# A change to a kernel

A Trainium2 kernel in Tile for eight cores. Each change is traced through the code before it is run; then its result is given, and at the end why.

## The inputs

From the reference program:

~~~python
kernel_name = 'mk_adj_ffn_d1_adj_r2_a5049e'
~~~

The reference program's inputs, by name, type and shape, before any split over the cores:

~~~text
x: bfloat16 [10000, 128]
adj: bfloat16 [10000, 10000]
L0_gnn_item_feat: bfloat16 [10000, 128]
L0_gnn_W_item: bfloat16 [128, 128]
L0_gnn_b_item: bfloat16 [128]
L0_gnn_W_user: bfloat16 [128, 128]
L0_gnn_b_user: bfloat16 [128]
L0_ffn_gate_w: bfloat16 [128, 8]
L0_ffn_gate_b: bfloat16 [8]
L0_ffn_W1: bfloat16 [8, 128, 256]
L0_ffn_b1: bfloat16 [8, 256]
L0_ffn_W2: bfloat16 [8, 256, 128]
L0_ffn_b2: bfloat16 [8, 128]
~~~

## The kernel

This version passes the check below.

~~~python
from concourse import bass, mybir
from concourse.kernels.custom_comms.operand import get_peer_info
from concourse.libnrt import ArmIdentity, PhysicalAddress
BF = mybir.dt.bfloat16
F32 = mybir.dt.float32
U32 = mybir.dt.uint32
ALU = mybir.AluOpType
ACT = mybir.ActivationFunctionType
ET = mybir.EngineType
NBLK = 10
ROWS = 1250
QC = 2500
NB = 40
FS = 320
FO = 32
NCH = 4
CB = NB // NCH
RANKS = list(range(8))
GROUPS = [(0, 4), (4, 7), (7, 9), (9, 10)]
PHYS = {ArmIdentity(k, n=128).logical: k for k in range(128)}
def route(logical):
    return get_peer_info(PhysicalAddress.from_phys(PHYS[logical]), PhysicalAddress.from_phys(PHYS[logical - logical % 8]))
def input_shard_spec():
    ax = ("core_a", "core_b", "hbm")
    return {"x": (ax, None), "adj": (ax, None)}
def kernel(tc, ins, outs):
    nc = tc.nc
    adj, x, feat = ins["adj"], ins["x"], ins["L0_gnn_item_feat"]
    out = outs[0]
    with (
        tc.sbuf_pool(name="const", bufs=1) as cp,
        tc.sbuf_pool(name="tr", bufs=2) as tp,
        tc.sbuf_pool(name="work", bufs=3) as wp,
        tc.sbuf_pool(name="work2", bufs=2) as wp2,
        tc.psum_pool(name="pagg", bufs=2) as pagg,
        tc.psum_pool(name="pmisc", bufs=1) as pm,
        tc.psum_pool(name="ph", bufs=2) as ph,
    ):
        nat = [cp.tile([128, 4, 4, 640], BF, name=f"nat{i}") for i in range(3)]
        F = cp.tile([128, NB, FS], BF, name="F")
        xs = cp.tile([128, NBLK, 128], BF, name="xs")
        w1 = cp.tile([128, 8, 256], BF, name="w1")
        w2 = cp.tile([128, 8, 2, 128], BF, name="w2")
        outb = cp.tile([128, NBLK, 128], BF, name="outb")
        every = cp.tile([128, 8, NBLK, 128], BF, name="every")
        xnT = cp.tile([128, NBLK, 128], BF, name="xnT")
        mv1 = cp.tile([128, NBLK, 2], F32, name="mv1")
        rs1 = cp.tile([128, NBLK], F32, name="rs1")
        b1 = cp.tile([128, 2, 8], F32, name="b1")
        sa = [cp.tile([128, 131], BF, name=f"sa{i}") for i in range(2)]
        cwp = [cp.tile([128, 128], BF, name=f"cwp{i}") for i in range(2)]
        y = pm.tile([128, 4, 128], F32, name="y")
        bank = lambda name: pm.tile([128, 512], F32, name=name)
        W = lambda name, shape, dt=F32: wp.tile(shape, dt, name=name)
        def load_adj(blk, ch):
            n = nat[blk % 3]
            c0 = ch * CB * 64
            w = min(CB * 64, QC - c0)
            for g in range(4):
                col = g * QC + c0
                if blk < 9:
                    nc.sync.dma_start(
                        out=n[g * 32:g * 32 + 32, ch, :, :w],
                        in_=adj[:1152, col:col + w].rearrange("(r j b) c -> b j r c", j=32, b=9)[blk])
                else:
                    base = adj[1152:, col:col + w]
                    nc.sync.dma_start(
                        out=n[g * 32:g * 32 + 26, ch, :, :w],
                        in_=bass.AP(base.tensor, base.offset, [[10000, 26], [24 * 10000, 4], [1, w]]))
        def load_feat(ch):
            b0 = ch * CB
            b1_ = min(b0 + CB, NB - 1)
            for g in range(4):
                src = feat[g * QC:(g + 1) * QC, :]
                nc.sync.dma_start(
                    out=F[g * 32:g * 32 + 32, b0:b1_, FO:FO + 256],
                    in_=src[b0 * 64:b1_ * 64, :].rearrange("(b i q) c -> i b (q c)", i=32, q=2))
                if ch == NCH - 1:
                    nc.sync.dma_start(
                        out=F[g * 32:g * 32 + 2, NB - 1, FO:FO + 256],
                        in_=src[39 * 64:, :].rearrange("(i q) c -> i (q c)", q=2))
        def small(name, shape, src):
            t = cp.tile(shape, BF, name=name)
            nc.gpsimd.dma_start(out=t[:], in_=src)
            return t
        Ts, Ps = {}, {}
        def transpose_unit(blk, ch):
            if ch == 0:
                Ts[blk] = tp.tile([128, NB, 4, 32], U32, name="T")
            n = nat[blk % 3][:].bitcast(U32)
            nc.vector.transpose(
                out=Ts[blk][:, ch * CB:(ch + 1) * CB].rearrange("p b r j -> p r b j"),
                in_=n[:, ch, :, :].rearrange("p r (b i) -> p r b i", i=32))
        def stream_unit(blk, b0, n_):
            if b0 == 0:
                Ps[blk] = pagg.tile([128, 512], F32, name="P")
            Tb = Ts[blk][:].rearrange("p b r j -> p b (r j)").bitcast(BF).rearrange("p b (u q) -> p b u q", q=2)
            for b in range(b0, b0 + n_):
                for q in range(2):
                    nc.tensor.matmul(
                        Ps[blk][:, q:q + 129], lhsT=Tb[:, b, :, q], rhs=F[:, b, FO - 1 + q * 129:FO - 1 + q * 129 + 129],
                        start=(b == 0 and q == 0), stop=(b == NB - 1 and q == 1), skip_group_check=True)
        prologue = tc.manual_schedule(engines={ET.PE, ET.DVE, ET.Activation, ET.Pool, ET.SP})
        prologue.__enter__()
        nc.vector.memset(F[:, NB - 1, :], 0.0)
        nc.vector.memset(F[:, :, FO - 1:FO], 1.0)
        nc.vector.memset(F[:, :, FO + 256:FO + 257], 1.0)
        warm = cp.tile([1, 8], F32, name="warm")
        nc.vector.memset(warm[:], 0.0)
        nc.scalar.activation(out=warm[:], in_=warm[:], func=ACT.Gelu)
        wi_n = cp.tile([128, 128], BF, name="wi_n")
        wu_n = cp.tile([128, 128], BF, name="wu_n")
        for ch in range(NCH):
            load_adj(0, ch)
            load_feat(ch)
            if ch == 0:
                nc.sync.dma_start(out=xs[:, :9, :], in_=x[:1152, :].rearrange("(p b) c -> p b c", b=9))
            if ch == 1:
                nc.sync.dma_start(out=wi_n[:], in_=ins["L0_gnn_W_item"][:, :])
                nc.sync.dma_start(out=wu_n[:], in_=ins["L0_gnn_W_user"][:, :])
        ones = cp.tile([128, 128], F32, name="ones")
        nc.vector.memset(ones[:], 1.0)
        nc.vector.memset(xs[:, 9, :], 0.0)
        wi_p = cp.tile([128, 2, 128], BF, name="wi_p")
        nc.vector.memset(wi_p[:], 0.0)
        gb8 = cp.tile([128, 8], BF, name="gb8")
        nc.vector.memset(gb8[:], 0.0)
        b2 = cp.tile([128, 128], BF, name="b2")
        nc.vector.memset(b2[:], 0.0)
        b1n = cp.tile([128, 256], BF, name="b1n")
        nc.vector.memset(b1n[:], 0.0)
        mhalf = cp.tile([128, NBLK], F32, name="mhalf")
        nc.vector.memset(mhalf[:], -0.5)
        nc.gpsimd.memset(nat[0][:, 3, :, QC - 1920:], 0.0)
        ident = cp.tile([128, 128], F32, name="ident")
        nc.gpsimd.affine_select(out=ident[:], in_=ones[:], pattern=[[-1, 128]], base=0,
                                channel_multiplier=1, compare_op=ALU.is_equal, fill=0.0)
        identb = cp.tile([128, 128], BF, name="identb")
        nc.scalar.copy(out=identb[:], in_=ident[:])
        row = lambda e: identb[:, e:e + 1].broadcast_to([128, 128])
        for r in range(4):
            nc.gpsimd.dma_start(out=xs[r * 32:r * 32 + 26, 9, :], in_=x[1152 + r * 24:1152 + r * 24 + 26, :])
        nc.gpsimd.dma_start(out=b1n[0:8, :], in_=ins["L0_ffn_b1"][:, :])
        nc.gpsimd.dma_start(out=wi_p[:, 0, 0:1], in_=ins["L0_gnn_b_item"][:, None])
        nc.gpsimd.dma_start(out=wi_p[:, 1, 126:127], in_=ins["L0_gnn_b_item"][:, None])
        nc.gpsimd.dma_start(out=wi_p[:, 1, 127:128], in_=ins["L0_gnn_b_user"][:, None])
        nc.gpsimd.dma_start(out=gb8[0:1, :], in_=ins["L0_ffn_gate_b"][None, :])
        gw_b = small("gw_b", [128, 8], ins["L0_ffn_gate_w"][:, :])
        nc.gpsimd.dma_start(out=b2[0:8, :], in_=ins["L0_ffn_b2"][:, :])
        for t in sa:
            nc.gpsimd.memset(t[:, 130:131], 1.0)
        for t in cwp:
            nc.gpsimd.memset(t[:], 0.0)
        for i in (1, 2):
            nc.gpsimd.memset(nat[i][:, 3, :, QC - 1920:], 0.0)
        wiT = cp.tile([128, 2, 128], BF, name="wiT")
        wuT = cp.tile([128, 128], BF, name="wuT")
        gw = cp.tile([128, 8], F32, name="gw")
        iota = cp.tile([128, 8], F32, name="iota")
        for ch in range(NCH):
            load_adj(1, ch)
        nc.sync.dma_start(out=w1[:], in_=ins["L0_ffn_W1"][:, :, :].rearrange("e d h -> d e h"))
        for ch in range(NCH):
            load_adj(2, ch)
        nc.sync.dma_start(out=w2[:], in_=ins["L0_ffn_W2"][:, :, :].rearrange("e (p k) d -> p e k d", k=2))
        def ln_stats(b0, b1_):
            for blk in range(b0, b1_):
                st = wp.tile([128, 6], F32, name="st1")
                nc.vector.bn_stats(out=st[:], in_=xs[:, blk, :])
                nc.vector.bn_aggr(out=mv1[:, blk, :], in_=st[:])
        def ln_x():
            for blk in range(NBLK):
                nc.vector.tensor_scalar(out=outb[:, blk, :], in0=xs[:, blk, :], scalar1=mv1[:, blk, 0:1],
                                        scalar2=rs1[:, blk:blk + 1], op0=ALU.subtract, op1=ALU.mult)
        def ln_xT(b0, b1_):
            ptb = bank("C")[:].bitcast(BF)
            for blk in range(b0, b1_):
                nc.tensor.transpose(ptb[:, (blk - b0) * 128:(blk - b0 + 1) * 128], outb[:, blk, :], identb[:])
            nc.scalar.copy(out=xnT[:, b0:b1_, :], in_=ptb[:, :(b1_ - b0) * 128])
        def setup_weights():
            ptb = bank("A")[:].bitcast(BF)
            nc.scalar.copy(out=wi_p[:, 0, 1:128], in_=wi_n[:, 0:127])
            nc.scalar.copy(out=wi_p[:, 1, 125:126], in_=wi_n[:, 127:128])
            for k in range(2):
                nc.tensor.transpose(ptb[:, k * 128:k * 128 + 128], wi_p[:, k, :], identb[:])
            nc.tensor.transpose(ptb[:, 256:384], wu_n[:], identb[:])
            for k in range(2):
                nc.tensor.transpose(ptb[:, 384 + 128 * k:512 + 128 * k], b1nv[:, k, :], identb[:])
            nc.scalar.copy(out=wiT[:].rearrange("p k c -> p (k c)"), in_=ptb[:, 0:256])
            nc.scalar.copy(out=wuT[:], in_=ptb[:, 256:384])
            nc.scalar.copy(out=b1[:], in_=ptb[:, 384:640].rearrange("p (k e) -> p k e", k=2)[:, :, 0:8])
            nc.scalar.mul(out=gb8[:], in_=gb8[:], mul=0.5)
            nc.scalar.mul(out=gw[:], in_=gw_b[:], mul=0.5)
        def rstd_x():
            nc.gpsimd.tensor_scalar(out=rs1[:], in0=mv1[:, :, 1], scalar1=1e-5, scalar2=None, op0=ALU.add)
            nc.gpsimd.tensor_tensor(out=rs1[:], in0=rs1[:], in1=mhalf[:], op=ALU.pow)
            for e in range(8):
                nc.gpsimd.memset(iota[:, e:e + 1], float(e))
        def prologue_step(g):
            if g == 0:
                ln_x()
            if g == 2:
                setup_weights()
            if g in (5, 6, 7):
                ln_xT((g - 5) * 4, min((g - 4) * 4, NBLK))
        b1nv = b1n[:].rearrange("e (p k) -> e k p", k=2)
        transpose_unit(0, 0)
        ln_stats(0, 8)
        transpose_unit(0, 1)
        ln_stats(8, 10)
        rstd_x()
        load_adj(3, 0)
        load_adj(3, 1)
        prologue.__exit__(None, None, None)
        w1v = w1[:].rearrange("d e (p k) -> d e k p", k=2)
        class Post:
            def __init__(self, blk):
                self.blk = blk
            def sums_out(self):
                nc.scalar.copy(out=sa[self.blk % 2][:, 0:130], in_=Ps[self.blk][:, 0:130])
            def sums_T(self):
                ptb = bank("A")[:].bitcast(BF)
                nc.tensor.transpose(ptb[:, 0:128], sa[self.blk % 2][:, 0:128], identb[:])
                nc.tensor.transpose(ptb[:, 128:256], sa[self.blk % 2][:, 3:131], identb[:])
                self.aT = W("aT", [128, 2, 128], BF)
                nc.scalar.copy(out=self.aT[:].rearrange("p k c -> p (k c)"), in_=ptb[:, 0:256])
            def gnn(self):
                self.p2 = bank("A")
                p2 = self.p2[:, 0:128]
                nc.tensor.matmul(p2, lhsT=xnT[:, self.blk, :], rhs=wuT[:], start=True, stop=False)
                for k in range(2):
                    nc.tensor.matmul(p2, lhsT=self.aT[:, k, :], rhs=wiT[:, k, :], start=False, stop=(k == 1))
            def resid(self):
                self.x1 = W("x1", [128, 128])
                nc.vector.scalar_tensor_tensor(out=self.x1[:], in0=self.p2[:, 0:128], scalar=0.0, in1=xs[:, self.blk, :],
                                               op0=ALU.max, op1=ALU.add)
            def stats(self):
                self.st = W("st", [128, 6])
                nc.vector.bn_stats(out=self.st[:], in_=self.x1[:])
            def aggr(self):
                self.mv = W("mv", [128, 2])
                nc.vector.bn_aggr(out=self.mv[:], in_=self.st[:])
            def rstd(self):
                self.rs = W("rs", [128, 1])
                nc.gpsimd.tensor_scalar(out=self.rs[:], in0=self.mv[:, 1:2], scalar1=1e-5, scalar2=None, op0=ALU.add)
                nc.gpsimd.tensor_tensor(out=self.rs[:], in0=self.rs[:], in1=mhalf[:, 0:1], op=ALU.pow)
            def norm(self):
                nm = W("nm", [128, 1])
                nc.gpsimd.tensor_scalar(out=nm[:], in0=self.mv[:, 0:1], scalar1=self.rs[:], scalar2=-1.0, op0=ALU.mult, op1=ALU.mult)
                self.xn = W("xn", [128, 128])
                nc.scalar.activation(out=self.xn[:], in_=self.x1[:], func=ACT.Identity, bias=nm[:], scale=self.rs[:])
            def norm_dve(self):
                self.xn = W("xn", [128, 128])
                nc.vector.tensor_scalar(out=self.xn[:], in0=self.x1[:], scalar1=self.mv[:, 0:1], scalar2=self.rs[:],
                                        op0=ALU.subtract, op1=ALU.mult)
            def norm_T(self, fast=False):
                p3 = bank("A")
                nc.tensor.transpose(p3[:, 0:128], self.xn[:], ident[:])
                self.nT = W("nT", [128, 128])
                self.nTb = W("nTb", [128, 128], BF)
                if fast:
                    nc.vector.tensor_copy(out=self.nTb[:], in_=p3[:, 0:128])
                    nc.scalar.copy(out=self.nT[:], in_=p3[:, 0:128])
                else:
                    nc.scalar.copy(out=self.nT[:], in_=p3[:, 0:128])
                    nc.gpsimd.tensor_copy(out=self.nTb[:], in_=self.nT[:])
            def gate(self):
                self.p4 = bank("B")
                nc.tensor.matmul(self.p4[:, 0:8], lhsT=row(0), rhs=gb8[:], start=True, stop=False)
                nc.tensor.matmul(self.p4[:, 0:8], lhsT=self.nT[:], rhs=gw[:], start=False, stop=True)
            def top(self):
                self.mx = W("mx", [128, 8])
                nc.vector.max(out=self.mx[:], in_=self.p4[:, 0:8])
            def top_i(self):
                self.ix = W("ix", [128, 8], U32)
                nc.vector.max_index(out=self.ix[:], in_max=self.mx[:], in_values=self.p4[:, 0:8])
            def tanh(self):
                self.th = W("th", [128, 8])
                nc.scalar.activation(out=self.th[:], in_=self.p4[:, 0:8], func=ACT.Tanh, scale=-1.0, bias=self.mx[:, 0:1])
            def mask(self, eng=None):
                eng = eng or nc.gpsimd
                ixf = W("ixf", [128, 2])
                eng.tensor_copy(out=ixf[:], in_=self.ix[:, 0:2])
                m0 = W("m0", [128, 8])
                eng.tensor_scalar(out=m0[:], in0=iota[:], scalar1=ixf[:, 0:1], scalar2=None, op0=ALU.is_equal)
                self.m = W("m1", [128, 8])
                eng.tensor_scalar(out=self.m[:], in0=iota[:], scalar1=ixf[:, 1:2], scalar2=None, op0=ALU.is_equal)
                eng.tensor_add(out=self.m[:], in0=self.m[:], in1=m0[:])
            def den(self):
                self.de = W("de", [128, 8])
                nc.vector.tensor_scalar(out=self.de[:], in0=self.th[:], scalar1=1.0, scalar2=None, op0=ALU.add)
            def den_r(self):
                nc.vector.reciprocal(out=self.de[:], in_=self.de[:])
            def exps(self):
                self.sm = W("sm", [128, 1])
                self.ex = W("ex", [128, 8])
                nc.vector.scalar_tensor_tensor(out=self.ex[:], in0=self.th[:], scalar=1.0, in1=self.de[:],
                                               op0=ALU.subtract, op1=ALU.mult, accum_out=self.sm[:])
            def sum_r(self):
                nc.vector.reciprocal(out=self.sm[:], in_=self.sm[:])
            def weights(self):
                self.cw = W("cw", [128, 8])
                nc.vector.scalar_tensor_tensor(out=self.cw[:], in0=self.ex[:], scalar=self.sm[:], in1=self.m[:],
                                               op0=ALU.mult, op1=ALU.mult)
            def weights_b(self, eng=None):
                (eng or nc.gpsimd).tensor_copy(out=cwp[self.blk % 2][:, 0:8], in_=self.cw[:])
            def weights_T(self, fast=False):
                ptb = bank("C")[:].bitcast(BF)
                nc.tensor.transpose(ptb[:, 0:128], cwp[self.blk % 2][:], identb[:])
                self.cT = W("cT", [128, 128], BF)
                if fast:
                    nc.vector.tensor_copy(out=self.cT[:], in_=ptb[:, 0:128])
                else:
                    nc.scalar.copy(out=self.cT[:], in_=ptb[:, 0:128])
            def bias2(self):
                self.p6 = bank("C")
                nc.tensor.matmul(self.p6[:, 0:128], lhsT=self.cT[:], rhs=b2[:], start=True, stop=True)
            def resid2(self):
                self.w = W("w", [128, 128])
                nc.vector.tensor_add(out=self.w[:], in0=self.p6[:, 0:128], in1=self.x1[:])
            def ffn1(self, e):
                if e == 0:
                    self.h1 = wp2.tile([128, 16, 128], BF, name="h1")
                hp = ph.tile([128, 4, 128], F32, name="hp")
                for k in range(2):
                    nc.tensor.matmul(hp[:, k, :], lhsT=w1v[:, e, k, :], rhs=self.nTb[:], start=True, stop=True)
                for k in range(2):
                    nc.scalar.activation(out=self.h1[:, 2 * e + k, :], in_=hp[:, k, :], func=ACT.Gelu, bias=b1[:, k, e:e + 1])
            def ffn1_bias(self, c4):
                hp = ph.tile([128, 4, 128], F32, name="hp")
                for k in range(4):
                    nc.tensor.matmul(hp[:, k, :], lhsT=b1nv[:, k % 2, :], rhs=row(c4 * 2 + k // 2),
                                     start=(k == 0), stop=False, skip_group_check=True)
                return hp
            def ffn1_pair(self, c4, hp):
                if c4 == 0:
                    self.h1 = wp2.tile([128, 16, 128], BF, name="h1")
                for k in range(4):
                    nc.tensor.matmul(hp[:, k, :], lhsT=w1v[:, c4 * 2 + k // 2, k % 2, :], rhs=self.nTb[:],
                                     start=False, stop=True, skip_group_check=True)
                nc.scalar.activation(out=self.h1[:, c4 * 4:c4 * 4 + 4, :], in_=hp[:], func=ACT.Gelu)
            def ffn2(self, e, yt=None):
                yt = yt or y
                for k in range(2):
                    nc.tensor.matmul(yt[:, e % 4, :], lhsT=self.h1[:, 2 * e + k, :], rhs=w2[:, e, k, :], start=(k == 0), stop=(k == 1))
            def scale(self, e):
                self.z = wp2.tile([128, 128], F32, name=f"z{e % 4}")
                nc.scalar.activation(out=self.z[:], in_=y[:, e % 4, :], func=ACT.Identity, scale=self.cw[:, e:e + 1])
                self.zs = getattr(self, "zs", []) + [self.z]
            def add(self, e):
                nc.gpsimd.tensor_add(out=self.zs[e][:], in0=self.zs[e][:], in1=self.zs[e - 1][:])
            def finish(self):
                nc.gpsimd.tensor_add(out=outb[:, self.blk, :], in0=self.zs[7][:], in1=self.w[:])
            def acc(self, e, yt=None):
                o = outb[:, self.blk, :] if e == 7 else self.w[:]
                nc.vector.scalar_tensor_tensor(out=o, in0=(yt or y)[:, e % 4, :], scalar=self.cw[:, e:e + 1], in1=self.w[:],
                                               op0=ALU.mult, op1=ALU.add)
            def op(self, o, part):
                if part == 0:
                    if 17 <= o < 25: self.scale(o - 17)
                    if 19 <= o < 26: self.add(o - 18)
                    if o == 26: self.finish()
                if part == 1:
                    if o == 0: self.sums_out()
                    if o == 1: self.sums_T()
                    if o == 2: self.gnn()
                    if o == 3: self.resid()
                    if o == 4: self.stats()
                    if o == 5:
                        self.aggr()
                        self.rstd()
                    if o == 7: self.norm()
                    if o == 8: self.norm_T()
                    if o == 9: self.gate()
                    if o == 10: self.top()
                    if o == 11:
                        self.top_i()
                        self.tanh()
                    if o == 12:
                        self.mask()
                        self.den()
                    if o == 13: self.den_r()
                    if o == 14: self.exps()
                    if o == 15: self.sum_r()
                    if o == 16:
                        self.weights()
                        self.weights_b()
                    if o == 17: self.weights_T()
                    if o == 18: self.bias2()
                    if o == 19: self.resid2()
                if part == 2:
                    if 9 <= o < 17: self.ffn1(o - 9)
                    if 16 <= o < 24: self.ffn2(o - 16)
        def send(i):
            b0, b1_ = GROUPS[i]
            for arm in tc.SwitchCoreId([ET.Pool], n=128):
                r = arm.logical % 8
                if r:
                    to = route(arm.logical)
                    cc.remote_dma(every[:, r, b0:b1_, :], outb[:, b0:b1_, :], remote_sem=cc.sems[i], pid=to.peer_pid,
                                  routing_id=to.peer_routing_id, dma_engine_mask=to.peer_dma_mask)
                else:
                    cc.wait_entry_barrier(synchronizes=[every[:, 0, b0:b1_, :]])
        def store(i):
            b0, b1_ = GROUPS[i]
            ranks = out[:, :].rearrange("(r i) c -> r i c", r=8)
            for arm in tc.SwitchCoreId([ET.Pool, ET.SP], n=128):
                if arm.logical % 8 == 0:
                    n = sum(route(arm.logical + q).peer_dma_mask.bit_count() for q in RANKS[1:])
                    cc.wait_inc(cc.sems[i], n, acquire=[every[:, 1:, b0:b1_, :]])
                    for r, src in ((slice(0, 1), outb[:].rearrange("p (o b) c -> p o b c", o=1)), (slice(1, 8), every[:, 1:])):
                        if b1_ <= 9:
                            nc.sync.dma_start(
                                out=ranks[r, :1152].rearrange("r (p b) c -> p r b c", b=9)[:, :, b0:b1_],
                                in_=src[:, :, b0:b1_, :])
                        else:
                            for g in range(4):
                                n_ = 24 if g < 3 else 26
                                nc.sync.dma_start(
                                    out=ranks[r, 1152 + 24 * g:1152 + 24 * g + n_].rearrange("r j c -> j r c"),
                                    in_=src[g * 32:g * 32 + n_, :, 9, :])
        posts = [Post(b) for b in range(NBLK)]
        with (
            tc.collective(replica_groups=[RANKS], shared_outs=[every[:]], sems=len(GROUPS)) as cc,
            tc.manual_schedule(engines={ET.PE, ET.DVE, ET.Activation, ET.Pool, ET.SP}),
        ):
            for g in range(8 * NBLK):
                k, sl = divmod(g, 8)
                stream_unit(k, sl * 5, 5)
                if g % 2 == 0 and g // 2 + 2 < NCH * NBLK:
                    n, ch = divmod(g // 2 + 2, NCH)
                    transpose_unit(n, ch)
                    if n + 3 < NBLK:
                        load_adj(n + 3, ch)
                if g < 8:
                    prologue_step(g)
                for part in range(3):
                    for b in range(max(k - 4, 0), k):
                        posts[b].op(g - 8 * (b + 1), part)
                if g == 59:
                    send(0)
                if g == 72:
                    store(0)
            p6, p7, p8, p9 = posts[6:]
            p9.sums_out()
            p8.norm_T(fast=True)
            p7.weights()
            p7.weights_b(nc.vector)
            for o in (24, 25, 26):
                p6.op(o, 0)
            p9.sums_T()
            p8.gate()
            p7.ffn1(7)
            hp = p8.ffn1_bias(0)
            p7.weights_T(fast=True)
            p8.ffn1_pair(0, hp)
            p9.gnn()
            p9.resid()
            send(1)
            for e in range(4):
                p7.ffn2(e)
            p8.top()
            p9.stats()
            p9.aggr()
            p9.rstd()
            p8.top_i()
            p8.tanh()
            p7.bias2()
            p7.resid2()
            hp = p8.ffn1_bias(1)
            p8.ffn1_pair(1, hp)
            p9.norm_dve()
            p8.mask()
            for e in range(4):
                p7.scale(e)
                if e:
                    p7.add(e)
            p8.den()
            p9.norm_T(fast=True)
            p8.den_r()
            p9.gate()
            p8.exps()
            hp = p8.ffn1_bias(2)
            p8.ffn1_pair(2, hp)
            p8.sum_r()
            hp = p8.ffn1_bias(3)
            p8.ffn1_pair(3, hp)
            p9.top()
            p8.weights()
            p9.top_i()
            p8.weights_b(nc.vector)
            p9.tanh()
            p9.mask()
            p8.weights_T(fast=True)
            hp = p9.ffn1_bias(0)
            p9.ffn1_pair(0, hp)
            p8.bias2()
            p9.den()
            for e in range(4, 8):
                p7.ffn2(e)
            for e in range(4, 8):
                p7.scale(e)
                p7.add(e)
            p7.finish()
            hp = p9.ffn1_bias(1)
            p9.ffn1_pair(1, hp)
            p8.resid2()
            p9.den_r()
            ya = pagg.tile([128, 4, 128], F32, name="P")
            for e in range(4):
                p8.ffn2(e, ya)
            for e in range(4):
                p8.acc(e, ya)
                if e == 1:
                    p9.exps()
                if e == 3:
                    p9.sum_r()
            hp = p9.ffn1_bias(2)
            p9.ffn1_pair(2, hp)
            for e in range(4, 8):
                p8.ffn2(e)
            p9.weights()
            p9.weights_b(nc.vector)
            hp = p9.ffn1_bias(3)
            p9.ffn1_pair(3, hp)
            p9.weights_T(fast=True)
            for e in range(4, 8):
                p8.acc(e)
            send(2)
            p9.bias2()
            p9.resid2()
            yb = pagg.tile([128, 4, 128], F32, name="P")
            for e in range(4):
                p9.ffn2(e, yb)
                p9.acc(e, yb)
            for e in range(4, 8):
                p9.ffn2(e)
                p9.acc(e)
            send(3)
            for i in (1, 2, 3):
                store(i)
~~~

## The check

Each version is built for the chip and then run in the instruction-level simulator with its race detector on. The run must end, and the outputs must be finite and agree with the reference within bounds. A version can fail by a data race, a semaphore race, a deadlock, NaN or inf, wrong values, a read of memory that it has not written, or a refusal by the build. The simulator fills memory that was never written with NaN and refuses most reads of bytes that still belong to an earlier tile. Tile gives a tile its slot at its first write; tiles of one tag take their slots in the order in which the code first writes them, while other ready work may be reordered; a deadlock over slots is found when the kernel is built.

## Change 1, to the kernel above

~~~diff
--- before.py
+++ after.py
@@ -49,7 +49,8 @@
         b1 = cp.tile([128, 2, 8], F32, name="b1")
         sa = [cp.tile([128, 131], BF, name=f"sa{i}") for i in range(2)]
         cwp = [cp.tile([128, 128], BF, name=f"cwp{i}") for i in range(2)]
-        y = pm.tile([128, 4, 128], F32, name="y")
+        ys = [pm.tile([128, 4, 128], F32, name=f"y{i}") for i in range(2)]
+        y = lambda e: ys[e % 2][:, e // 2 % 4, :]
         bank = lambda name: pm.tile([128, 512], F32, name=name)
         W = lambda name, shape, dt=F32: wp.tile(shape, dt, name=name)
         def load_adj(blk, ch):
@@ -265,7 +266,7 @@
                     nc.scalar.copy(out=self.nT[:], in_=p3[:, 0:128])
                     nc.gpsimd.tensor_copy(out=self.nTb[:], in_=self.nT[:])
             def gate(self):
-                self.p4 = bank("B")
+                self.p4 = bank("C")
                 nc.tensor.matmul(self.p4[:, 0:8], lhsT=row(0), rhs=gb8[:], start=True, stop=False)
                 nc.tensor.matmul(self.p4[:, 0:8], lhsT=self.nT[:], rhs=gw[:], start=False, stop=True)
             def top(self):
@@ -339,21 +340,20 @@
                     nc.tensor.matmul(hp[:, k, :], lhsT=w1v[:, c4 * 2 + k // 2, k % 2, :], rhs=self.nTb[:],
                                      start=False, stop=True, skip_group_check=True)
                 nc.scalar.activation(out=self.h1[:, c4 * 4:c4 * 4 + 4, :], in_=hp[:], func=ACT.Gelu)
-            def ffn2(self, e, yt=None):
-                yt = yt or y
+            def ffn2(self, e, y=y):
                 for k in range(2):
-                    nc.tensor.matmul(yt[:, e % 4, :], lhsT=self.h1[:, 2 * e + k, :], rhs=w2[:, e, k, :], start=(k == 0), stop=(k == 1))
+                    nc.tensor.matmul(y(e), lhsT=self.h1[:, 2 * e + k, :], rhs=w2[:, e, k, :], start=(k == 0), stop=(k == 1))
             def scale(self, e):
                 self.z = wp2.tile([128, 128], F32, name=f"z{e % 4}")
-                nc.scalar.activation(out=self.z[:], in_=y[:, e % 4, :], func=ACT.Identity, scale=self.cw[:, e:e + 1])
+                nc.scalar.activation(out=self.z[:], in_=y(e), func=ACT.Identity, scale=self.cw[:, e:e + 1])
                 self.zs = getattr(self, "zs", []) + [self.z]
             def add(self, e):
                 nc.gpsimd.tensor_add(out=self.zs[e][:], in0=self.zs[e][:], in1=self.zs[e - 1][:])
             def finish(self):
                 nc.gpsimd.tensor_add(out=outb[:, self.blk, :], in0=self.zs[7][:], in1=self.w[:])
-            def acc(self, e, yt=None):
+            def acc(self, e, y=y):
                 o = outb[:, self.blk, :] if e == 7 else self.w[:]
-                nc.vector.scalar_tensor_tensor(out=o, in0=(yt or y)[:, e % 4, :], scalar=self.cw[:, e:e + 1], in1=self.w[:],
+                nc.vector.scalar_tensor_tensor(out=o, in0=y(e), scalar=self.cw[:, e:e + 1], in1=self.w[:],
                                                op0=ALU.mult, op1=ALU.add)
             def op(self, o, part):
                 if part == 0:
@@ -385,9 +385,9 @@
                     if o == 16:
                         self.weights()
                         self.weights_b()
-                    if o == 17: self.weights_T()
-                    if o == 18: self.bias2()
-                    if o == 19: self.resid2()
+                    if o == 20: self.weights_T()
+                    if o == 21: self.bias2()
+                    if o == 22: self.resid2()
                 if part == 2:
                     if 9 <= o < 17: self.ffn1(o - 9)
                     if 16 <= o < 24: self.ffn2(o - 16)
@@ -426,6 +426,11 @@
         ):
             for g in range(8 * NBLK):
                 k, sl = divmod(g, 8)
+                def post(part):
+                    for b in range(max(k - 4, 0), k):
+                        posts[b].op(g - 8 * (b + 1), part)
+                post(0)
+                post(2)
                 stream_unit(k, sl * 5, 5)
                 if g % 2 == 0 and g // 2 + 2 < NCH * NBLK:
                     n, ch = divmod(g // 2 + 2, NCH)
@@ -434,9 +439,7 @@
                         load_adj(n + 3, ch)
                 if g < 8:
                     prologue_step(g)
-                for part in range(3):
-                    for b in range(max(k - 4, 0), k):
-                        posts[b].op(g - 8 * (b + 1), part)
+                post(1)
                 if g == 59:
                     send(0)
                 if g == 72:
@@ -507,6 +510,7 @@
             p8.resid2()
             p9.den_r()
             ya = pagg.tile([128, 4, 128], F32, name="P")
+            ya = (lambda t: lambda e: t[:, e % 4, :])(ya)
             for e in range(4):
                 p8.ffn2(e, ya)
             for e in range(4):
@@ -530,6 +534,7 @@
             p9.bias2()
             p9.resid2()
             yb = pagg.tile([128, 4, 128], F32, name="P")
+            yb = (lambda t: lambda e: t[:, e % 4, :])(yb)
             for e in range(4):
                 p9.ffn2(e, yb)
                 p9.acc(e, yb)
~~~

### Trace

1. The diff, hunk by hunk.
 - `y` (one PSUM tile, tag y) becomes `ys`, two tiles with tags y0 and y1, and `y = lambda e: ys[e % 2][:, e // 2 % 4, :]`.
 - `gate` takes its tile `p4` from tag C instead of B.
 - `ffn2`, `scale` and `acc` index through `y(e)`, with default `y=y`.
 - `weights_T`, `bias2`, `resid2` move from o = 17, 18, 19 to 20, 21, 22 in `op`.
 - The main loop issues `post(0)`, `post(2)` before `stream_unit`, and `post(1)` last.
 - `ya` and `yb` are wrapped in lambdas. The order of calls in the tail is not altered.

2. PSUM space. `pm` has bufs=1 and had tags y, A, B, C. It now has y0, y1, A, C, since `bank("B")` was used only in `gate`. With `pagg` (2) and `ph` (2) that is 8 banks, and the Trainium skill (PSUM) gives 8 per partition. A [128, 4, 128] fp32 tile is 2 KiB per partition, exactly one bank. It fits.

3. Indices of `y(e)`. e = 0, 2, 4, 6 give `ys[0]` slots 0, 1, 2, 3; e = 1, 3, 5, 7 give `ys[1]` slots 0 to 3. All eight are distinct. The default `y=y` is evaluated in the class body, after the lambda is bound. `ya` passes through `(lambda t: ...)(ya)`, so t is the tile and not the rebound name; e there runs 0 to 3. `yb` is the same. Each result has shape [128, 128], as before.

4. Could `start=(k == 0)` wipe a neighbour's partial sum in the shared bank? `ffn2` issues k=0 and k=1 consecutively on PE, so each group closes before the next opens in that bank. The flag clears bits and leaves the finished data. No sum is lost.

5. The loop order: does anything now read before its producer? With b = k-1, o = sl.
 - `ffn1(0)` at o=9 reads `nTb`, written by `norm_T` at o=8 in part 1 of the previous g.
 - `ffn2(0)` at o=16 reads `h1` rows written at o=9. `ffn2(7)` at o=23 reads rows written at o=16.
 - `scale(0)` at o=17 reads `cw`, written at o=16 part 1, and `y(0)`, written at o=16 part 2.
 - `finish` at o=26 reads `w`, now written at o=22.
 At o=24, `scale(7)` of block b reads `ys[1]` slot 3 while block b+1, at its o=16, runs `ffn2(0)` into `ys[0]`. Every producer precedes its reader.

6. Lifetimes stretched by the shift. `x1` is first written at o=3 and last read at o=22. Its tag has bufs=3, so block b+3 writes at b's o=27. `cwp[blk % 2]` is written at o=16 and read at o=20; block b+2 rewrites it at b's o=32. `cw` lasts to o=24, and its slot returns at o=40. All close.

7. Tag C in the main loop, one slot. Block b+1 is eight behind block b.
 - b's o=17: `gate` of b+1 (its o=9) writes C.
 - o=18: `top`. o=19: `top_i` and `tanh` of b+1, the last readers of that `p4`.
 - o=20: `weights_T` of b takes C and copies it to `cT`.
 - o=21: `bias2` takes C. o=22: `resid2` reads it.
 - o=25: `gate` of b+2.
 `ln_xT` uses C at g = 5, 6, 7, and the first `gate` is at g=17. The move from 17 to 20 is what makes this sequence possible; at 17 the two would overlap. Inside the loop tag C is used one tile at a time.

8. State when the loop ends, g=79, k=9, sl=7. p8 is at o=7, so `norm` is done. p7 is at o=15, so `sum_r` and `ffn1(6)` are done and its `weights_T` is still owed. p6 is at o=23: `resid2` was issued at o=22 and `ffn2(7)` at o=23. The tail supplies p6's ops 24 to 26 (`scale(7)`, `add(6)`, `add(7)`, `finish`), so p6 loses nothing from the move. Tag C is free after p6's `resid2` has read it.

9. Tag C in the tail, in the printed order:
 - `p8.gate()` : PE writes a new C tile, kept as `p8.p4`.
 - `p7.ffn1(7)`, `hp = p8.ffn1_bias(0)`: tag hp only.
 - `p7.weights_T(fast=True)`: `ptb = bank("C")`, then `nc.tensor.transpose(ptb[:, 0:128], cwp[...], identb[:])`, then `nc.vector.tensor_copy(out=self.cT[:], in_=ptb[:, 0:128])`.
 - later: `p8.top()` with `nc.vector.max(out=self.mx[:], in_=self.p4[:, 0:8])`, then `p8.top_i()` and `p8.tanh()`, all reading `p8.p4`.
 Question: can the transpose get the slot while `p8.p4` still has three readers to come? Tag C has bufs=1, and a slot comes back only when every accessor of its tile is done. So the transpose must wait for `p8.top`, `p8.top_i` and `p8.tanh`.

10. Can those readers run first? The tail lies inside `tc.manual_schedule(engines={ET.PE, ET.DVE, ET.Activation, ET.Pool, ET.SP})`, which covers PE and DVE, so their queues take the written order. On DVE, the `tensor_copy` into `cT` is written before `nc.vector.max` of p8. The Trainium skill (the TensorE page) calls VectorE's queue strict FIFO. The cycle is:
 - PE transpose of p7 waits for the release of `p8.p4`;
 - that release waits for DVE `max` of p8;
 - `max` stands behind the DVE copy into `cT`;
 - the copy waits for the PE transpose.
 Before the change `p4` was in B and the transpose in C, so no edge joined them. If the schedule could lift `max`, `max_index` and `tanh` above the copy the cycle would open, but a manual schedule naming these engines leaves little room for that.

11. The rest of tag C in the tail. `p7.bias2` comes after `p8.tanh`. `p9.gate` follows `p7.resid2`. `p8.weights_T(fast=True)` follows `p9.tanh`, and `p8.bias2` and `p9.weights_T` follow in turn. These are orderly; only `p7.weights_T` falls between a `gate` and its readers.

12. The rest of the tail. `p7.ffn2(0..3)` comes before the scales of e = 0 to 3, and e = 4 to 7 later, in their own slots. `p8.ffn2(4..7)` follows `p7.scale(7)` and reuses slots 2 and 3 under ordinary dependencies. The sends, stores and semaphores are untouched.

13. Weighing. Space, indices, accumulation and the main loop hold. The tail contains a circular wait on tag C between `p8.gate` and `p7.weights_T(fast=True)`, independent of timing, and slot cycles are found when the kernel is built. The forecast is a deadlock, reported at build; the remaining doubt is whether the builder may move the three readers of `p8.p4` forward.

Verdict before the run: it deadlocks (chance of passing: 5 in 100).

### Result

The version deadlocked.

~~~text
concourse.bass_interp.DeadlockException: Deadlock detected!
Tile C_2639 (needed by I-2640, InstMatmult from kernel.py::310) is waiting for a slot of tag 'C' (without tag= or offset=, a tile's tag is its name) of pool 'pmisc' (bufs=1); all of that tag's slots are held by C_2626.
If the tiles on a line above must be live at the same time, raise bufs= for their tag or give some of them another tag.
Core 0, ins I-2642, InstTensorCopy from kernel.py::313 deadlocked waiting for instruction I-2640, InstMatmult from kernel.py::310 to complete in instruction I-2642
Core 0, ins I-2644, InstMatmult from kernel.py::340 deadlocked waiting for instruction I-2640, InstMatmult from kernel.py::310 to start in instruction I-2644
Core 0, ins I-2645, InstMatmult from kernel.py::340 deadlocked waiting for instruction I-2644, InstMatmult from kernel.py::340 to start in instruction I-2645
Core 0, ins I-2646, InstMatmult from kernel.py::340 deadlocked waiting for instruction I-2644, InstMatmult from kernel.py::340 to start in instruction I-2646
Core 0, ins I-2648, InstActivation from kernel.py::342 deadlocked waiting for instruction I-2644, InstMatmult from kernel.py::340 to complete in instruction I-2648
Core 0, ins I-2648, InstActivation from kernel.py::342 deadlocked waiting for instruction I-2646, InstMatmult from /
~~~

## Trying a fix

Step 10 of the trace found this cycle: C_2639 is p7's `weights_T` tile, C_2626 likely `p8.p4`; I-2640 is the transpose and I-2642 the `cT` copy ahead of p8's `max`. Giving p7's transpose tag C before `p8.gate()` breaks it within four banks.

~~~diff
--- before.py
+++ after.py
@@ -453,8 +453,8 @@
                 p6.op(o, 0)
             p9.sums_T()
+            p7.weights_T(fast=True)
             p8.gate()
             p7.ffn1(7)
             hp = p8.ffn1_bias(0)
-            p7.weights_T(fast=True)
             p8.ffn1_pair(0, hp)
             p9.gnn()
~~~

The transpose takes C after p6's `resid2`, and its `cT` copy releases it for `p8.gate`. p7's `weights_b` is already written above. The later users then follow one at a time: p8's readers, `p7.bias2`, `p7.resid2`, `p9.gate` and its readers, then p8's and p9's weights and bias tiles. No count or space changes. The small remaining risk is a fault elsewhere in the change that the deadlock hid. Chance of passing: 93 in 100.

The patched version passed the check.

The run confirms that with p7's `weights_T` written before `p8.gate()` the version builds and passes; it was not run on a chip. The patch cures the fault for the check and keeps the two y banks and the later ops. It gives up some overlap: p8's gate matmuls can no longer start before p7's `cT` copy has released tag C. The printed tail shows no other place to mend.

## Why change 1 failed

The rule is the check's: a tile gets its slot at its first write, and with bufs=1 that write waits for every use of the tile before it. Under a manual schedule those uses must therefore be written ahead of anything that waits for the new tile on their engines. Before the change, `self.p4 = bank("B")` kept the gate's tile on a slot of its own, so the tail's order was harmless.

On a chip. The build stops while the instructions are being ordered, so no program exists and nothing reaches a chip.

The trace in hindsight. The forecast was right, and steps 9 and 10 decided it. Step 11's "only `p7.weights_T` falls between a `gate` and its readers" agrees with the printed tail, and the patched version passed with that one call moved. Step 10's "leaves little room for that" was a guess about the builder; the result settles that the readers were not moved ahead. Step 1 is wrong where it gives `scale` the default `y=y`: `ffn2` and `acc` have it, and `scale` reads the outer `y`. Nothing in the forecast rests on that.

To carry over. When a tile is moved to another tag with bufs=1 under a manual schedule, walk every place that uses that tag, the hand-written tail as well as the loop, and check that each use of the tile that holds the slot is written ahead of anything on its own engine that waits, directly or through other engines, for the next tile's first write. With more slots the same holds for the tile whose slot the next one needs.
